# A change to a kernel

A Trainium2 kernel in Tile for eight cores. Each change is traced through the code before it is run; then its result is given, and at the end why.

## The inputs

From the reference program:

~~~python
kernel_name = 'mk_adaln_d1_jaxref_r8_479349'
_drawn_inputs = setup_float32
def setup_float32(seed: int=0):
    np.random.seed(seed)
    _w = jnp.asarray
    def _L0_attn_setup():
        import jax, jax.numpy as jnp
        import numpy as np
        B, S, H = (4, 256, 256)
        key = jax.random.key(0)
        k1, k2, k3 = jax.random.split(key, 3)
        xav_qkv = float(np.sqrt(6.0 / (H + 3 * H)))
        xav_out = float(np.sqrt(6.0 / (H + H)))
        return {'hidden_states': jax.random.normal(k1, (B, S, H), dtype=jnp.float32), 'w_qkv': jax.random.uniform(k2, (3 * H, H), minval=-xav_qkv, maxval=xav_qkv, dtype=jnp.float32), 'b_qkv': jnp.zeros((3 * H,), dtype=jnp.float32), 'w_out': jax.random.uniform(k3, (H, H), minval=-xav_out, maxval=xav_out, dtype=jnp.float32), 'b_out': jnp.zeros((H,), dtype=jnp.float32)}
    _L0_attn_in = _L0_attn_setup()
    def _L0_ffn_setup():
        import jax, jax.numpy as jnp
        import numpy as np
        GROUP_SIZE = 64
        def ternary_quant(w_fp32, g=GROUP_SIZE):
            w = w_fp32.astype(jnp.bfloat16)
            w_g = w.reshape(-1, g)
            scale = jnp.clip(jnp.mean(jnp.abs(w_g), axis=-1, keepdims=True), 1e-08, None)
            q = jnp.clip(jnp.round(w_g / scale), -1, 1)
            w_hat = (q * scale).reshape(w.shape)
            return w + jax.lax.stop_gradient(w_hat - w)
        def rms_norm(x):
            eps = jnp.finfo(x.dtype).eps.astype(jnp.float32)
            xf = x.astype(jnp.float32)
            inv = jax.lax.rsqrt(jnp.mean(xf * xf, axis=-1, keepdims=True) + eps)
            return (xf * inv).astype(x.dtype)
        key = jax.random.key(0)
        k1, k2, k3 = jax.random.split(key, 3)
        B, S, D = (2, 256, 256)
        H = 4 * D
        x = jax.random.normal(k1, (B, S, D), dtype=jnp.float32).astype(jnp.bfloat16)
        w_gate_up = jax.random.normal(k2, (2 * H, D), dtype=jnp.float32) * 0.02
        w_proj = jax.random.normal(k3, (D, H), dtype=jnp.float32) * 0.02
        return {'x': x, 'w_gate_up': w_gate_up, 'w_proj': w_proj}
    _L0_ffn_in = _L0_ffn_setup()
    _L0_c = _w((lambda *s: np.random.randn(*s).astype(np.float32) * 0.05)(2, 256))
    _L0_wmod = _w((lambda *s: np.random.randn(*s).astype(np.float32) * 0.05)(256, 6 * 256) * 256 ** (-0.5))
    _d = {'L0_attn_hidden_states': _L0_attn_in['hidden_states'], 'L0_attn_w_qkv': _L0_attn_in['w_qkv'], 'L0_attn_b_qkv': _L0_attn_in['b_qkv'], 'L0_attn_w_out': _L0_attn_in['w_out'], 'L0_attn_b_out': _L0_attn_in['b_out'], 'L0_ffn_w_gate_up': _L0_ffn_in['w_gate_up'], 'L0_ffn_w_proj': _L0_ffn_in['w_proj'], 'L0_c': _L0_c, 'L0_wmod': _L0_wmod}
    _x0 = _d['L0_attn_hidden_states']
    _d['L0_attn_hidden_states'] = jax.random.normal(jax.random.fold_in(jax.random.key(0), 1), (2, 512, 256), dtype=_x0.dtype)
    del _x0
    return _d
def setup_float32(seed=0):
    import zlib
    import numpy as np
    out = dict(_drawn_inputs(seed))
    spreads = {'L0_attn_b_qkv': (0.0, 0.333), 'L0_attn_b_out': (0.0, 0.338)}
    factors = {}
    for name, (base, spread) in spreads.items():
        noise = np.random.default_rng([zlib.crc32(name.encode()), seed]).standard_normal(out[name].shape)
        drawn = base * np.exp(spread * noise) if base else spread * noise
        out[name] = jnp.asarray(drawn.astype(out[name].dtype))
    for name, factor in factors.items():
        out[name] = (out[name] * factor).astype(out[name].dtype)
    return out
def setup_inputs():
    return {k: jnp.asarray(v).astype(jnp.bfloat16) for k, v in setup_float32(0).items()}
~~~

## The kernel

This version passes the check below.

~~~python
from contextlib import ExitStack
import concourse.bass as bass
from concourse import mybir
from concourse.libnrt import PhysicalAddress, get_dma_mask_from_physical, logical_to_physical_core_id
from concourse.masks import make_identity
BF = mybir.dt.bfloat16
F32 = mybir.dt.float32
I16 = mybir.dt.int16
ALU = mybir.AluOpType
AF = mybir.ActivationFunctionType
X = mybir.AxisListType.X
E = mybir.EngineType
def input_shard_spec():
    return {
        "L0_attn_hidden_states": ("core_a", None, None),
        "L0_c": ("core_a", None),
        "L0_ffn_w_gate_up": (("core_a", "core_b", "hbm"), None),
        "L0_ffn_w_proj": (None, ("core_a", "core_b", "hbm")),
    }
def kernel(tc, ins, outs):
    nc = tc.nc
    x, c = ins["L0_attn_hidden_states"], ins["L0_c"]
    wqkv, bqkv = ins["L0_attn_w_qkv"], ins["L0_attn_b_qkv"]
    wout, bout = ins["L0_attn_w_out"], ins["L0_attn_b_out"]
    wgu, wpj, wmod = ins["L0_ffn_w_gate_up"], ins["L0_ffn_w_proj"], ins["L0_wmod"]
    out = outs[0]
    T, V_, S_, G_, Y_ = nc.tensor, nc.vector, nc.scalar, nc.gpsimd, nc.sync
    with (
        tc.sbuf_pool(name="sb", bufs=1) as sb,
        tc.psum_pool(name="ps", bufs=1) as pp,
        ExitStack() as gather,
    ):
        def bank(b, dt=F32):
            return pp.tile([128, 512 if dt == F32 else 1024], dt, name="b%d" % b, tag="b%d" % b)
        def t(shape, dt, name):
            return sb.tile(shape, dt, name=name)
        x_all = t([128, 4, 256], BF, "x_all")
        wn = t([128, 768], BF, "wn")
        cT = t([128, 2], BF, "cT")
        wm = [t([128, 2, w], BF, "wm%d" % i) for i, w in enumerate((512, 256, 768))]
        wq = t([128, 6, 256], BF, "wq")
        wo = t([128, 2, 256], BF, "wo")
        brow = t([8, 128], BF, "brow")
        bq = t([128, 8], BF, "bq")
        ident = t([128, 128], BF, "ident")
        ones = t([128, 128], BF, "ones")
        epst = t([128, 2], F32, "epst")
        bones = t([128, 128], BF, "bones")
        c0011 = t([128, 4], F32, "c0011")
        dmy = t([128, 512], BF, "dmy")
        dps = [bank(7)]
        def warm(n, w=512):
            for _ in range(n):
                T.matmul(dps[0][:, 0:w], lhsT=dmy[:, 0:128], rhs=dmy[:, 0:w], start=True, stop=True)
        yn = t([128, 4, 256], BF, "yn")
        yf = [t([64, 4, 256], BF, "yf%d" % h) for h in range(2)]
        wmr = wmod[:, :].rearrange("(k p) n -> p k n", p=128)
        wqr = wqkv[:, :].rearrange("(j p) d -> p j d", p=128)
        xr = x[0, :, :].rearrange("(t p) d -> p t d", p=128)
        with tc.manual_schedule(engines={E.PE, E.DVE, E.Activation, E.Pool, E.SP}):
            Y_.dma_start(out=x_all[:, 0:2, :], in_=xr[:, 0:2, :])
            S_.dma_start(out=x_all[:, 2:4, :], in_=xr[:, 2:4, :])
            Y_.dma_start(out=cT[:], in_=c[0, :].rearrange("(k p) -> p k", p=128))
            S_.dma_start(out=wq[:, 0:4, :], in_=wqr[:, 0:4, :])
            Y_.dma_start(out=wm[0][:], in_=wmr[:, :, 0:512])
            Y_.dma_start(out=wm[1][:], in_=wmr[:, :, 512:768])
            Y_.dma_start(out=wn[:, 0:512].rearrange("p (a d) -> p a d", a=2), in_=wgu[:, :].rearrange("(a p) d -> p a d", p=128))
            Y_.dma_start(out=wo[:], in_=wout[:, :].rearrange("(j p) d -> p j d", p=128))
            Y_.dma_start(out=wq[:, 4:6, :], in_=wqr[:, 4:6, :])
            Y_.dma_start(out=wn[:, 512:768].rearrange("p (a d) -> p a d", a=2), in_=wpj[:, :].rearrange("(a p) d -> p a d", p=128))
            Y_.dma_start(out=wm[2][:], in_=wmr[:, :, 768:1536])
            S_.preload_act_table_set("natural_log_exp_and_others")
            V_.memset(dmy[:], 0.0)
            V_.memset(ones[:], 1.0)
            V_.memset(bones[:], 0.0)
            V_.memset(bones[0:64, 0:64], 1.0)
            V_.memset(bones[64:128, 64:128], 1.0)
            V_.memset(yn[:], 0.0)
            V_.memset(c0011[:, 0:2], 0.0)
            V_.memset(c0011[:, 2:4], 1.0)
            make_identity(nc, ident[:])
            G_.dma_start(out=brow[0:6, :], in_=bqkv[:].rearrange("(k p) -> k p", p=128))
            G_.dma_start(out=brow[6:8, :], in_=bout[:].rearrange("(k p) -> k p", p=128))
            G_.memset(epst[:, 0:1], 1e-5)
            G_.memset(epst[:, 1:2], 1.1920928955078125e-07)
            G_.memset(yf[0][:], 0.0)
            G_.memset(yf[1][:], 0.0)
            pid_pe = T.partition_id()
            warm(5)
            st = t([128, 4, 6], F32, "st")
            mv = t([128, 4, 2], F32, "mv")
            rs = t([128, 4], F32, "rs")
            n1 = t([128, 4, 256], BF, "n1")
            ce = t([128, 2], F32, "ce")
            sc = t([128, 2], BF, "sc")
            V_.bn_stats(st[:, 0, :], x_all[:, 0, :])
            V_.bn_stats(st[:, 1, :], x_all[:, 1, :])
            V_.bn_aggr(mv[:, 0, :], st[:, 0, :])
            V_.bn_aggr(mv[:, 1, :], st[:, 1, :])
            S_.activation(ce[:], cT[:], AF.Exp, scale=-1.0)
            S_.activation(ce[:], ce[:], AF.Ln, bias=1.0)
            S_.activation(ce[:], ce[:], AF.Exp, scale=-1.0)
            G_.tensor_tensor(sc[:], ce[:], cT[:], ALU.mult)
            V_.bn_stats(st[:, 2, :], x_all[:, 2, :])
            V_.bn_stats(st[:, 3, :], x_all[:, 3, :])
            V_.bn_aggr(mv[:, 2, :], st[:, 2, :])
            V_.bn_aggr(mv[:, 3, :], st[:, 3, :])
            for h in range(2):
                S_.activation(rs[:, 2 * h:2 * h + 2], mv[:, 2 * h:2 * h + 2, 1], AF.Ln, bias=epst[:, 0:1])
                S_.activation(rs[:, 2 * h:2 * h + 2], rs[:, 2 * h:2 * h + 2], AF.Exp, scale=-0.5)
            ap_ = bank(0)
            for m in range(2):
                for k in range(2):
                    T.matmul(ap_[:, m * 256:(m + 1) * 256], lhsT=wq[:, k, m * 128:(m + 1) * 128], rhs=wq[:, 2 + k, :], start=k == 0, stop=k == 1)
            As = t([128, 2, 256], BF, "As")
            S_.copy(As[:], ap_[:].rearrange("p (m d) -> p m d", m=2))
            tp, tpo = bank(2, BF), bank(3, BF)
            for i in range(4):
                V_.tensor_scalar(n1[:, i, :], x_all[:, i, :], mv[:, i, 0:1], rs[:, i:i + 1], ALU.subtract, ALU.mult)
            def ntr(i):
                for k in range(2):
                    T.transpose(tp[:, k * 512 + i * 128:k * 512 + (i + 1) * 128], n1[:, i, k * 128:(k + 1) * 128], ident[:])
            md = [t([128, 4], F32, "md%d" % b) for b in range(2)]
            mg1 = t([128, 2], F32, "mg1")
            gg = [t([128, 2], F32, "gg%d" % b) for b in range(2)]
            gs = [t([128, 2], F32, "gs%d" % b) for b in range(2)]
            gm = t([128, 2], F32, "gm")
            us = t([128, 2], F32, "us")
            c16 = t([128, 2], F32, "c16")
            sab = t([128, 2], BF, "sab")
            def mod(dst, w, n):
                for j in range(n):
                    for k in range(2):
                        T.matmul(dst[:, j:j + 1], lhsT=w[:, k, j * 128:(j + 1) * 128], rhs=sc[:, k:k + 1], start=k == 0, stop=k == 1)
            def sh(b, k):
                return md[b][:, k:k + 1]
            def scl(b, k):
                return md[b][:, 2 + k:3 + k]
            ntr(0)
            ntr(1)
            mp0 = bank(4)
            mod(mp0, wm[0], 4)
            ntr(2)
            for k in range(2):
                T.transpose(tpo[:, k * 128:(k + 1) * 128], n1[:].rearrange("p t d -> p (t d)")[:, bass.ds((pid_pe % 4) * 256 + k * 128, 128)], ident[:])
            upb = bank(1, BF)
            T.transpose(upb[:, 0:8], brow[:, :], ident[0:8, 0:8])
            ntr(3)
            ug = bank(5)
            mod(ug, wm[1], 2)
            hq = t([128, 2, 128], BF, "hq")
            V_.tensor_tensor(md[0][:], mp0[:, 0:4], c0011[:], ALU.add)
            V_.tensor_scalar(hq[:, 0, :], tpo[:, 0:128], scl(0, 0), sh(0, 0), ALU.mult, ALU.add)
            V_.tensor_scalar(hq[:, 1, :], tpo[:, 128:256], scl(0, 1), sh(0, 1), ALU.mult, ALU.add)
            S_.copy(bq[:], upb[:, 0:8])
            for m in range(2):
                for k in range(2):
                    T.matmul(ug[:, 2 + m:3 + m], lhsT=wq[:, 2 + k, m * 128:(m + 1) * 128], rhs=bq[:, k:k + 1], start=k == 0, stop=k == 1)
            nT = [t([128, 512], BF, "nT%d" % k) for k in range(2)]
            for k in range(2):
                S_.copy(nT[k][:], tp[:, k * 512:(k + 1) * 512])
            V_.tensor_scalar(gs[0][:], ug[:, 0:2], 0.0, 2.0, ALU.is_ge, ALU.mult)
            V_.tensor_copy(gg[0][:], ug[:, 0:2])
            V_.scalar_tensor_tensor(gm[:], gg[0][:], -1.0, gg[0][:], ALU.mult, ALU.max)
            V_.tensor_scalar(gm[:], gm[:], 0.25, None, ALU.max)
            V_.tensor_copy(us[:], ug[:, 2:4])
            G_.tensor_scalar(c16[:], md[0][:, 2:4], 0.0625, None, ALU.mult)
            G_.tensor_copy(sab[:], md[0][:, 0:2])
            V_.scalar_tensor_tensor(gg[0][:], gs[0][:], -1.0, gm[:], ALU.add, ALU.mult)
            absw = t([128, 768], BF, "absw")
            sgn = t([128, 768], BF, "sgn")
            sT = t([128, 768], BF, "sT")
            cmp = t([128, 768], BF, "cmp")
            wsh = t([128, 768], BF, "wsh")
            tqg = bank(6, BF)
            for a in range(2):
                for k in range(2):
                    T.transpose(tqg[:, k * 256 + a * 128:k * 256 + (a + 1) * 128], wn[:, a * 256 + k * 128:a * 256 + (k + 1) * 128], ident[:])
            S_.activation(absw[:, 0:512], tqg[:, 0:512], AF.Abs)
            qp = bank(0)
            for m in range(2):
                for k in range(2):
                    T.matmul(qp[:, m * 128:(m + 1) * 128], lhsT=As[:, k, m * 128:(m + 1) * 128], rhs=hq[:, k, :], start=k == 0, stop=k == 1)
            dga = t([128, 2, 128], BF, "dga")
            for k in range(2):
                V_.tensor_scalar(dga[:, k, :], ident[:], gg[0][:, k:k + 1], None, ALU.mult)
            qT = t([128, 2, 128], BF, "qT")
            for m in range(2):
                V_.tensor_scalar(qT[:, m, :], qp[:, m * 128:(m + 1) * 128], us[:, m:m + 1], c16[:, m:m + 1], ALU.add, ALU.mult)
            wtp = bank(1)
            for k in range(2):
                for j in range(2):
                    T.matmul(wtp[:, k * 256 + j * 128:k * 256 + (j + 1) * 128], lhsT=wo[:, j, k * 128:(k + 1) * 128], rhs=dga[:, j, :], start=True, stop=True)
            woT = t([128, 2, 256], BF, "woT")
            S_.copy(woT[:], wtp[:].rearrange("p (k o) -> p k o", k=2))
            sp_ = bank(3)
            for k in range(2):
                T.matmul(sp_[:], lhsT=qT[:, k, :], rhs=nT[k][:], start=k == 0, stop=k == 1)
            S_.activation(sgn[:, 0:512], tqg[:, 0:512], AF.Sign)
            ssg = bank(2)
            T.matmul(ssg[:], lhsT=bones[:], rhs=absw[:, 0:512], start=True, stop=True)
            nm = t([128, 1], F32, "nm")
            V_.tensor_reduce(nm[:], sp_[:], X, ALU.max, negate=True)
            V_.tensor_scalar(sT[:, 0:512], ssg[:], 1.0 / 64, 1e-8, ALU.mult, ALU.max)
            V_.scalar_tensor_tensor(cmp[:, 0:512], sT[:, 0:512], 0.5, absw[:, 0:512], ALU.mult, ALU.is_lt)
            tq2 = bank(5, BF)
            for a in range(2):
                T.transpose(tq2[:, a * 128:(a + 1) * 128], wn[:, 512 + a * 128:512 + (a + 1) * 128], ident[:])
            bp_ = bank(0)
            for m in range(2):
                for k in range(2):
                    T.matmul(bp_[:, m * 256:(m + 1) * 256], lhsT=wq[:, 4 + k, m * 128:(m + 1) * 128], rhs=woT[:, k, :], start=k == 0, stop=k == 1)
            Bs = t([128, 2, 256], BF, "Bs")
            Ph = [t([128, 256], BF, "P%d" % h) for h in range(2)]
            sm = t([128, 2], F32, "sm")
            for h in range(2):
                S_.activation(Ph[h][:], sp_[:, h * 256:(h + 1) * 256], AF.Exp, bias=nm[:], accum_out=sm[:, h:h + 1])
            mp1 = bank(7)
            mod(mp1, wm[2], 6)
            PT = [t([128, 256], BF, "PT%d" % h) for h in range(2)]
            ptp = [bank(1, BF), bank(4, BF)]
            for h in range(2):
                for i in range(2):
                    T.transpose(ptp[h][:, i * 128:(i + 1) * 128], Ph[h][:, i * 128:(i + 1) * 128], ident[:])
                S_.copy(PT[h][:], ptp[h][:, 0:256])
            V_.tensor_tensor(cmp[:, 0:512], cmp[:, 0:512], sgn[:, 0:512], ALU.mult)
            V_.tensor_tensor(wsh[:, 0:512], cmp[:, 0:512], sT[:, 0:512], ALU.mult)
            wallg = t([128, 8, 512], BF, "wallg")
            wallp = t([128, 8, 256], BF, "wallp")
            cc = gather.enter_context(tc.collective(replica_groups=[list(range(8))], shared_outs=[wallg[:], wallp[:]], sems=2))
            i0 = cc.remote_dma_broadcast_einops(wallg[:], wsh[:, 0:512], remote_sem=cc.sems[0], repeat="R p f -> S p R f")
            bb = bank(6)
            for k in range(2):
                T.matmul(bb[:, 0:256], lhsT=bq[:, 4 + k:5 + k].broadcast_to([128, 128]), rhs=woT[:, k, :], start=k == 0, stop=False)
            for k in range(2):
                T.matmul(bb[:, k * 128:(k + 1) * 128], lhsT=bq[:, 6 + k:7 + k].broadcast_to([128, 128]), rhs=dga[:, k, :], start=False, stop=False)
            T.matmul(bb[:, 0:256], lhsT=ident[:], rhs=x_all[:].rearrange("p t d -> p (t d)")[:, bass.ds((pid_pe % 4) * 256, 256)], start=False, stop=False)
            ct = [bank(2), bank(3)]
            for h in range(2):
                for c_ in range(2):
                    for i in range(2):
                        T.matmul(ct[c_][:, 0:128], lhsT=n1[:, 2 * h + i, c_ * 128:(c_ + 1) * 128], rhs=PT[h][:, i * 128:(i + 1) * 128], start=h == 0 and i == 0, stop=h == 1 and i == 1)
            S_.copy(Bs[:], bp_[:].rearrange("p (m d) -> p m d", m=2))
            cT_ = t([128, 2, 128], BF, "cT_")
            V_.tensor_scalar(cT_[:, 0, :], ct[0][:, 0:128], scl(0, 0), None, ALU.mult)
            S_.activation(cT_[:, 1, :], ct[1][:, 0:128], AF.Copy, scale=scl(0, 1))
            for k in range(2):
                T.matmul(bb[:, 0:256], lhsT=sab[:, k:k + 1].broadcast_to([128, 128]), rhs=Bs[:, k, :], start=False, stop=k == 1)
            op_ = bank(0)
            for k in range(2):
                T.matmul(op_[:, 0:256], lhsT=cT_[:, k, :], rhs=Bs[:, k, :], start=k == 0, stop=k == 1)
            xb = t([128, 256], F32, "xb")
            S_.copy(xb[:], bb[:, 0:256])
            rsum = t([128, 1], F32, "rsum")
            V_.tensor_tensor(rsum[:], sm[:, 0:1], sm[:, 1:2], ALU.add)
            V_.reciprocal(rsum[:], rsum[:])
            S_.activation(absw[:, 512:768], tq2[:, 0:256], AF.Abs)
            ss2 = bank(4)
            T.matmul(ss2[:, 0:256], lhsT=bones[:], rhs=absw[:, 512:768], start=True, stop=True)
            x2 = t([128, 256], F32, "x2")
            V_.scalar_tensor_tensor(x2[:], op_[:, 0:256], rsum[:], xb[:], ALU.mult, ALU.add)
            S_.copy(mg1[:], mp1[:, 4:6])
            S_.activation(sgn[:, 512:768], tq2[:, 0:256], AF.Sign)
            st2 = t([128, 6], F32, "st2")
            mv2 = t([128, 2], F32, "mv2")
            rs2 = t([128, 1], F32, "rs2")
            n2 = t([128, 256], BF, "n2")
            V_.bn_stats(st2[:], x2[:])
            V_.tensor_tensor(md[1][:], mp1[:, 0:4], c0011[:], ALU.add)
            V_.bn_aggr(mv2[:], st2[:])
            S_.activation(rs2[:], mv2[:, 1:2], AF.Ln, bias=epst[:, 0:1])
            S_.activation(rs2[:], rs2[:], AF.Exp, scale=-0.5)
            S_.preload_act_table_set("silu_and_others")
            V_.tensor_scalar(sT[:, 512:768], ss2[:, 0:256], 1.0 / 64, 1e-8, ALU.mult, ALU.max)
            dgb = t([128, 2, 128], BF, "dgb")
            G_.tensor_scalar(gs[1][:], mg1[:], 0.0, 2.0, ALU.is_ge, ALU.mult)
            G_.tensor_scalar(gs[1][:], gs[1][:], -1.0, None, ALU.add)
            G_.tensor_tensor(gg[1][:], mg1[:], gs[1][:], ALU.mult)
            G_.tensor_scalar(gg[1][:], gg[1][:], 0.25, None, ALU.max)
            G_.tensor_tensor(gg[1][:], gg[1][:], gs[1][:], ALU.mult)
            V_.tensor_scalar(n2[:], x2[:], mv2[:, 0:1], rs2[:], ALU.subtract, ALU.mult)
            V_.scalar_tensor_tensor(cmp[:, 512:768], sT[:, 512:768], 0.5, absw[:, 512:768], ALU.mult, ALU.is_lt)
            dps[0] = bank(1)
            warm(8)
            t2 = [bank(2, BF), bank(3, BF)]
            for k in range(2):
                T.transpose(t2[k][:, 0:128], n2[:, k * 128:(k + 1) * 128], ident[:])
            h2T = t([128, 2, 128], BF, "h2T")
            for k in range(2):
                V_.tensor_scalar(h2T[:, k, :], t2[k][:, 0:128], scl(1, k), sh(1, k), ALU.mult, ALU.add)
            V_.tensor_tensor(cmp[:, 512:768], cmp[:, 512:768], sgn[:, 512:768], ALU.mult)
            V_.tensor_tensor(wsh[:, 512:768], cmp[:, 512:768], sT[:, 512:768], ALU.mult)
            i1 = cc.remote_dma_broadcast_einops(wallp[:], wsh[:, 512:768], remote_sem=cc.sems[1], repeat="R p f -> S p R f")
            for k in range(2):
                G_.tensor_scalar(dgb[:, k, :], ident[:], gg[1][:, k:k + 1], None, ALU.mult)
            cc.wait_inc(cc.sems[0], i0, acquire=[wallg[:]])
            cc.wait_inc(cc.sems[1], i1, acquire=[wallp[:]])
            gather.close()
            GB = t([128, 256], F32, "GB")
            hid = t([128, 8, 128], BF, "hid")
            sg = t([128, 8, 128], F32, "sg")
            def gu(base, q, b):
                pt = bank(b)
                for j in (2 * q, 2 * q + 1):
                    for k in range(2):
                        T.matmul(pt[:, (j % 2) * 128:(j % 2 + 1) * 128], lhsT=wallg[:, base + j // 2, k * 256 + (j % 2) * 128:k * 256 + (j % 2 + 1) * 128], rhs=h2T[:, k, :], start=k == 0, stop=k == 1)
                return pt
            def pv(z):
                return z[:, 0:256].rearrange("p (j t) -> p j t", j=2)
            def act(q, gp, up):
                sl = slice(2 * q, 2 * q + 2)
                S_.activation(sg[:, sl, :], pv(gp), AF.Silu)
                V_.tensor_tensor(hid[:, sl, :], sg[:, sl, :], pv(up), ALU.mult)
            def ymm(q):
                for j in (2 * q, 2 * q + 1):
                    T.matmul(ssp[:, 0:128], lhsT=hid[:, j, :], rhs=hid[:, j, :], start=j == 0, stop=j == 7)
                for j in (2 * q, 2 * q + 1):
                    T.matmul(yy[:, 0:256], lhsT=hid[:, j, :], rhs=wallp[:, j, :], start=j == 0, stop=j == 7)
            gb0 = gu(0, 0, 0), gu(4, 0, 4)
            act(0, *gb0)
            gb1 = gu(0, 1, 5), gu(4, 1, 6)
            act(1, *gb1)
            gbp = bank(7)
            T.matmul(gbp[:, 0:256], lhsT=ones[:], rhs=dgb[:].rearrange("p a d -> p (a d)"), start=True, stop=True)
            S_.copy(GB[:], gbp[:, 0:256])
            yy, ssp = bank(1), bank(2)
            gb2 = gu(0, 2, 0), gu(4, 2, 4)
            act(2, *gb2)
            gb3 = gu(0, 3, 5), gu(4, 3, 6)
            act(3, *gb3)
            S_.preload_act_table_set("natural_log_exp_and_others")
            for q in range(4):
                ymm(q)
            dsc = t([128, 128], F32, "dsc")
            ms = t([128, 1], F32, "ms")
            V_.scalar_tensor_tensor(dsc[:], ssp[:, 0:128], 1.0, ident[:], ALU.mult, ALU.mult, accum_out=ms[:])
            rr = t([128, 1], F32, "rr")
            S_.activation(rr[:], ms[:], AF.Ln, bias=epst[:, 1:2], scale=1.0 / 1024)
            S_.activation(rr[:], rr[:], AF.Exp, scale=-0.5)
            yt = t([128, 256], F32, "yt")
            V_.tensor_tensor(yt[:], yy[:, 0:256], GB[:], ALU.mult)
            yo = t([128, 256], BF, "yo")
            V_.scalar_tensor_tensor(yo[:], yt[:], rr[:], x2[:], ALU.mult, ALU.add)
        outr = out[:, :, :].rearrange("b (r p) d -> b p r d", p=128)
        with tc.collective(replica_groups=[list(range(8))], shared_outs=[yn[:], yf[0][:], yf[1][:]], sems=3) as cc:
            sn, sf = cc.sems[0], cc.sems[1:3]
            for arm in tc.SwitchCoreId([E.Pool], n=256):
                rank = arm.logical % 8
                phys = [logical_to_physical_core_id(arm.logical - rank + r, arm.node_id_4, trn_type="TRN2") for r in range(8)]
                masks = [get_dma_mask_from_physical(p, phys[0]) for p in phys]
                to = PhysicalAddress.from_phys(phys[0], node_id=arm.node_id_4)
                to = dict(pid=to.pnc, routing_id=to.rid, dma_engine_mask=masks[rank])
                if rank < 4:
                    cc.remote_dma(yn[:, rank, :], yo[:], remote_sem=sn, **to)
                else:
                    for h in range(2):
                        cc.remote_dma(yf[h][:, rank - 4, :], yo[h * 64:(h + 1) * 64, :], remote_sem=sf[h], **to)
                if rank == 0:
                    cc.wait_inc(sn, sum(bin(m).count("1") for m in masks[0:4]), acquire=[yn[:]])
                    for h in range(2):
                        cc.wait_inc(sf[h], sum(bin(m).count("1") for m in masks[4:8]), acquire=[yf[h][:]])
        nc.sync.dma_start(out=outr[0], in_=yn[:])
        nc.scalar.dma_start(out=outr[1][0:64], in_=yf[0][:])
        nc.sync.dma_start(out=outr[1][64:128], in_=yf[1][:])
~~~

## The check

Each version is built for the chip and then run in the instruction-level simulator with its race detector on. The run must end, and the outputs must be finite and agree with the reference within bounds. A version can fail by a data race, a semaphore race, a deadlock, NaN or inf, wrong values, a read of memory that it has not written, or a refusal by the build. The simulator fills memory that was never written with NaN and refuses most reads of bytes that still belong to an earlier tile. Tile gives a tile its slot at its first write; tiles of one tag take their slots in the order in which the code first writes them, while other ready work may be reordered; a deadlock over slots is found when the kernel is built.

## Change 1, to the kernel above

~~~diff
--- before.py
+++ after.py
@@ -46,13 +46,13 @@
         ones = t([128, 128], BF, "ones")
         epst = t([128, 2], F32, "epst")
         bones = t([128, 128], BF, "bones")
-        c0011 = t([128, 4], F32, "c0011")
+        c0011 = t([128, 6], F32, "c0011")
         dmy = t([128, 512], BF, "dmy")
         dps = [bank(7)]
         def warm(n, w=512):
             for _ in range(n):
                 T.matmul(dps[0][:, 0:w], lhsT=dmy[:, 0:128], rhs=dmy[:, 0:w], start=True, stop=True)
-        yn = t([128, 4, 256], BF, "yn")
+        yn = t([128, 3, 256], BF, "yn")
         yf = [t([64, 4, 256], BF, "yf%d" % h) for h in range(2)]
         wmr = wmod[:, :].rearrange("(k p) n -> p k n", p=128)
         wqr = wqkv[:, :].rearrange("(j p) d -> p j d", p=128)
@@ -76,7 +76,7 @@
             V_.memset(bones[0:64, 0:64], 1.0)
             V_.memset(bones[64:128, 64:128], 1.0)
             V_.memset(yn[:], 0.0)
-            V_.memset(c0011[:, 0:2], 0.0)
+            V_.memset(c0011[:], 0.0)
             V_.memset(c0011[:, 2:4], 1.0)
             make_identity(nc, ident[:])
             G_.dma_start(out=brow[0:6, :], in_=bqkv[:].rearrange("(k p) -> k p", p=128))
@@ -120,12 +120,11 @@
             def ntr(i):
                 for k in range(2):
                     T.transpose(tp[:, k * 512 + i * 128:k * 512 + (i + 1) * 128], n1[:, i, k * 128:(k + 1) * 128], ident[:])
-            md = [t([128, 4], F32, "md%d" % b) for b in range(2)]
-            mg1 = t([128, 2], F32, "mg1")
-            gg = [t([128, 2], F32, "gg%d" % b) for b in range(2)]
+            md = [t([128, 4], F32, "md0"), t([128, 6], F32, "md1")]
             gs = [t([128, 2], F32, "gs%d" % b) for b in range(2)]
-            gm = t([128, 2], F32, "gm")
-            us = t([128, 2], F32, "us")
+            gm = [t([128, 2], F32, "gm%d" % b) for b in range(2)]
+            gg = [t([128, 2], F32, "gg0"), t([128, 2], BF, "gg1")]
+            ugs = t([128, 4], F32, "ugs")
             c16 = t([128, 2], F32, "c16")
             sab = t([128, 2], BF, "sab")
             def mod(dst, w, n):
@@ -136,6 +135,10 @@
                 return md[b][:, k:k + 1]
             def scl(b, k):
                 return md[b][:, 2 + k:3 + k]
+            def gate(b, raw):
+                G_.tensor_scalar(gs[b][:], raw, 0.0, 0.5, ALU.is_ge, ALU.subtract)
+                G_.tensor_scalar(gm[b][:], raw, 0.25, 2.0, ALU.abs_max, ALU.mult)
+                G_.tensor_tensor(gg[b][:], gs[b][:], gm[b][:], ALU.mult)
             ntr(0)
             ntr(1)
             mp0 = bank(4)
@@ -143,92 +146,88 @@
             ntr(2)
             for k in range(2):
                 T.transpose(tpo[:, k * 128:(k + 1) * 128], n1[:].rearrange("p t d -> p (t d)")[:, bass.ds((pid_pe % 4) * 256 + k * 128, 128)], ident[:])
+            ntr(3)
             upb = bank(1, BF)
             T.transpose(upb[:, 0:8], brow[:, :], ident[0:8, 0:8])
-            ntr(3)
             ug = bank(5)
             mod(ug, wm[1], 2)
-            hq = t([128, 2, 128], BF, "hq")
-            V_.tensor_tensor(md[0][:], mp0[:, 0:4], c0011[:], ALU.add)
-            V_.tensor_scalar(hq[:, 0, :], tpo[:, 0:128], scl(0, 0), sh(0, 0), ALU.mult, ALU.add)
-            V_.tensor_scalar(hq[:, 1, :], tpo[:, 128:256], scl(0, 1), sh(0, 1), ALU.mult, ALU.add)
-            S_.copy(bq[:], upb[:, 0:8])
+            hq = [t([128, 128], BF, "hq%d" % k) for k in range(2)]
+            V_.tensor_tensor(md[0][:], mp0[:, 0:4], c0011[:, 0:4], ALU.add)
+            V_.tensor_scalar(hq[0][:], tpo[:, 0:128], scl(0, 0), sh(0, 0), ALU.mult, ALU.add)
+            V_.tensor_copy(bq[:], upb[:, 0:8])
+            V_.tensor_scalar(hq[1][:], tpo[:, 128:256], scl(0, 1), sh(0, 1), ALU.mult, ALU.add)
             for m in range(2):
                 for k in range(2):
                     T.matmul(ug[:, 2 + m:3 + m], lhsT=wq[:, 2 + k, m * 128:(m + 1) * 128], rhs=bq[:, k:k + 1], start=k == 0, stop=k == 1)
             nT = [t([128, 512], BF, "nT%d" % k) for k in range(2)]
             for k in range(2):
                 S_.copy(nT[k][:], tp[:, k * 512:(k + 1) * 512])
-            V_.tensor_scalar(gs[0][:], ug[:, 0:2], 0.0, 2.0, ALU.is_ge, ALU.mult)
-            V_.tensor_copy(gg[0][:], ug[:, 0:2])
-            V_.scalar_tensor_tensor(gm[:], gg[0][:], -1.0, gg[0][:], ALU.mult, ALU.max)
-            V_.tensor_scalar(gm[:], gm[:], 0.25, None, ALU.max)
-            V_.tensor_copy(us[:], ug[:, 2:4])
+            V_.tensor_copy(ugs[:], ug[:, 0:4])
             G_.tensor_scalar(c16[:], md[0][:, 2:4], 0.0625, None, ALU.mult)
             G_.tensor_copy(sab[:], md[0][:, 0:2])
-            V_.scalar_tensor_tensor(gg[0][:], gs[0][:], -1.0, gm[:], ALU.add, ALU.mult)
-            absw = t([128, 768], BF, "absw")
-            sgn = t([128, 768], BF, "sgn")
-            sT = t([128, 768], BF, "sT")
-            cmp = t([128, 768], BF, "cmp")
-            wsh = t([128, 768], BF, "wsh")
+            gate(0, ugs[:, 0:2])
+            qp = bank(0)
+            for m in range(2):
+                for k in range(2):
+                    T.matmul(qp[:, m * 128:(m + 1) * 128], lhsT=As[:, k, m * 128:(m + 1) * 128], rhs=hq[k][:], start=k == 0, stop=k == 1)
+            qT = [t([128, 128], BF, "qT%d" % m) for m in range(2)]
+            for m in range(2):
+                V_.tensor_scalar(qT[m][:], qp[:, m * 128:(m + 1) * 128], ugs[:, 2 + m:3 + m], c16[:, m:m + 1], ALU.add, ALU.mult)
+            absw = [t([128, w], BF, "absw%d" % i) for i, w in enumerate((512, 256))]
+            sgn = [t([128, w], BF, "sgn%d" % i) for i, w in enumerate((512, 256))]
+            sT = [t([128, w], BF, "sT%d" % i) for i, w in enumerate((512, 256))]
+            cmp = [t([128, w], BF, "cmp%d" % i) for i, w in enumerate((512, 256))]
+            wsh = [t([128, w], BF, "wsh%d" % i) for i, w in enumerate((512, 256))]
             tqg = bank(6, BF)
             for a in range(2):
                 for k in range(2):
                     T.transpose(tqg[:, k * 256 + a * 128:k * 256 + (a + 1) * 128], wn[:, a * 256 + k * 128:a * 256 + (k + 1) * 128], ident[:])
-            S_.activation(absw[:, 0:512], tqg[:, 0:512], AF.Abs)
-            qp = bank(0)
-            for m in range(2):
-                for k in range(2):
-                    T.matmul(qp[:, m * 128:(m + 1) * 128], lhsT=As[:, k, m * 128:(m + 1) * 128], rhs=hq[:, k, :], start=k == 0, stop=k == 1)
+            S_.activation(absw[0][:], tqg[:, 0:512], AF.Abs)
+            S_.activation(sgn[0][:], tqg[:, 0:512], AF.Sign)
             dga = t([128, 2, 128], BF, "dga")
             for k in range(2):
                 V_.tensor_scalar(dga[:, k, :], ident[:], gg[0][:, k:k + 1], None, ALU.mult)
-            qT = t([128, 2, 128], BF, "qT")
-            for m in range(2):
-                V_.tensor_scalar(qT[:, m, :], qp[:, m * 128:(m + 1) * 128], us[:, m:m + 1], c16[:, m:m + 1], ALU.add, ALU.mult)
+            sp_ = bank(3)
+            for k in range(2):
+                T.matmul(sp_[:], lhsT=qT[k][:], rhs=nT[k][:], start=k == 0, stop=k == 1)
             wtp = bank(1)
             for k in range(2):
                 for j in range(2):
                     T.matmul(wtp[:, k * 256 + j * 128:k * 256 + (j + 1) * 128], lhsT=wo[:, j, k * 128:(k + 1) * 128], rhs=dga[:, j, :], start=True, stop=True)
+            ssg = bank(2)
+            T.matmul(ssg[:], lhsT=bones[:], rhs=absw[0][:], start=True, stop=True)
+            nm = t([128, 1], F32, "nm")
+            V_.tensor_reduce(nm[:], sp_[:], X, ALU.max, negate=True)
+            V_.tensor_scalar(sT[0][:], ssg[:], 1.0 / 64, 1e-8, ALU.mult, ALU.max)
+            V_.scalar_tensor_tensor(cmp[0][:], sT[0][:], 0.5, absw[0][:], ALU.mult, ALU.is_lt)
             woT = t([128, 2, 256], BF, "woT")
             S_.copy(woT[:], wtp[:].rearrange("p (k o) -> p k o", k=2))
-            sp_ = bank(3)
-            for k in range(2):
-                T.matmul(sp_[:], lhsT=qT[:, k, :], rhs=nT[k][:], start=k == 0, stop=k == 1)
-            S_.activation(sgn[:, 0:512], tqg[:, 0:512], AF.Sign)
-            ssg = bank(2)
-            T.matmul(ssg[:], lhsT=bones[:], rhs=absw[:, 0:512], start=True, stop=True)
-            nm = t([128, 1], F32, "nm")
-            V_.tensor_reduce(nm[:], sp_[:], X, ALU.max, negate=True)
-            V_.tensor_scalar(sT[:, 0:512], ssg[:], 1.0 / 64, 1e-8, ALU.mult, ALU.max)
-            V_.scalar_tensor_tensor(cmp[:, 0:512], sT[:, 0:512], 0.5, absw[:, 0:512], ALU.mult, ALU.is_lt)
             tq2 = bank(5, BF)
             for a in range(2):
                 T.transpose(tq2[:, a * 128:(a + 1) * 128], wn[:, 512 + a * 128:512 + (a + 1) * 128], ident[:])
+            mp1 = bank(7)
+            mod(mp1, wm[2], 6)
             bp_ = bank(0)
             for m in range(2):
                 for k in range(2):
                     T.matmul(bp_[:, m * 256:(m + 1) * 256], lhsT=wq[:, 4 + k, m * 128:(m + 1) * 128], rhs=woT[:, k, :], start=k == 0, stop=k == 1)
             Bs = t([128, 2, 256], BF, "Bs")
-            Ph = [t([128, 256], BF, "P%d" % h) for h in range(2)]
-            sm = t([128, 2], F32, "sm")
-            for h in range(2):
-                S_.activation(Ph[h][:], sp_[:, h * 256:(h + 1) * 256], AF.Exp, bias=nm[:], accum_out=sm[:, h:h + 1])
-            mp1 = bank(7)
-            mod(mp1, wm[2], 6)
+            P = t([128, 512], BF, "P")
+            S_.activation(P[:], sp_[:], AF.Exp, bias=nm[:])
+            S_.copy(Bs[:], bp_[:].rearrange("p (m d) -> p m d", m=2))
             PT = [t([128, 256], BF, "PT%d" % h) for h in range(2)]
             ptp = [bank(1, BF), bank(4, BF)]
             for h in range(2):
                 for i in range(2):
-                    T.transpose(ptp[h][:, i * 128:(i + 1) * 128], Ph[h][:, i * 128:(i + 1) * 128], ident[:])
-                S_.copy(PT[h][:], ptp[h][:, 0:256])
-            V_.tensor_tensor(cmp[:, 0:512], cmp[:, 0:512], sgn[:, 0:512], ALU.mult)
-            V_.tensor_tensor(wsh[:, 0:512], cmp[:, 0:512], sT[:, 0:512], ALU.mult)
+                    T.transpose(ptp[h][:, i * 128:(i + 1) * 128], P[:, (2 * h + i) * 128:(2 * h + i + 1) * 128], ident[:])
+            V_.tensor_copy(PT[1][:], ptp[1][:, 0:256])
+            S_.copy(PT[0][:], ptp[0][:, 0:256])
+            V_.tensor_tensor(cmp[0][:], cmp[0][:], sgn[0][:], ALU.mult)
+            V_.tensor_tensor(wsh[0][:], cmp[0][:], sT[0][:], ALU.mult)
             wallg = t([128, 8, 512], BF, "wallg")
             wallp = t([128, 8, 256], BF, "wallp")
             cc = gather.enter_context(tc.collective(replica_groups=[list(range(8))], shared_outs=[wallg[:], wallp[:]], sems=2))
-            i0 = cc.remote_dma_broadcast_einops(wallg[:], wsh[:, 0:512], remote_sem=cc.sems[0], repeat="R p f -> S p R f")
+            i0 = cc.remote_dma_broadcast_einops(wallg[:], wsh[0][:], remote_sem=cc.sems[0], repeat="R p f -> S p R f")
             bb = bank(6)
             for k in range(2):
                 T.matmul(bb[:, 0:256], lhsT=bq[:, 4 + k:5 + k].broadcast_to([128, 128]), rhs=woT[:, k, :], start=k == 0, stop=False)
@@ -236,112 +235,104 @@
                 T.matmul(bb[:, k * 128:(k + 1) * 128], lhsT=bq[:, 6 + k:7 + k].broadcast_to([128, 128]), rhs=dga[:, k, :], start=False, stop=False)
             T.matmul(bb[:, 0:256], lhsT=ident[:], rhs=x_all[:].rearrange("p t d -> p (t d)")[:, bass.ds((pid_pe % 4) * 256, 256)], start=False, stop=False)
             ct = [bank(2), bank(3)]
-            for h in range(2):
-                for c_ in range(2):
-                    for i in range(2):
-                        T.matmul(ct[c_][:, 0:128], lhsT=n1[:, 2 * h + i, c_ * 128:(c_ + 1) * 128], rhs=PT[h][:, i * 128:(i + 1) * 128], start=h == 0 and i == 0, stop=h == 1 and i == 1)
-            S_.copy(Bs[:], bp_[:].rearrange("p (m d) -> p m d", m=2))
-            cT_ = t([128, 2, 128], BF, "cT_")
-            V_.tensor_scalar(cT_[:, 0, :], ct[0][:, 0:128], scl(0, 0), None, ALU.mult)
-            S_.activation(cT_[:, 1, :], ct[1][:, 0:128], AF.Copy, scale=scl(0, 1))
+            for c_ in range(2):
+                for i in (2, 3, 0, 1):
+                    T.matmul(ct[c_][:, 0:128], lhsT=n1[:, i, c_ * 128:(c_ + 1) * 128], rhs=PT[i // 2][:, (i % 2) * 128:(i % 2 + 1) * 128], start=i == 2, stop=i == 1)
+            S_.activation(absw[1][:], tq2[:, 0:256], AF.Abs)
+            S_.activation(sgn[1][:], tq2[:, 0:256], AF.Sign)
+            cT_ = [t([128, 128], BF, "cT_%d" % k) for k in range(2)]
+            V_.tensor_scalar(cT_[0][:], ct[0][:, 0:128], scl(0, 0), None, ALU.mult)
+            S_.activation(cT_[1][:], ct[1][:, 0:128], AF.Copy, scale=scl(0, 1))
             for k in range(2):
                 T.matmul(bb[:, 0:256], lhsT=sab[:, k:k + 1].broadcast_to([128, 128]), rhs=Bs[:, k, :], start=False, stop=k == 1)
+            rp = bank(4)
+            for i in range(4):
+                T.matmul(rp[:, 0:1], lhsT=PT[i // 2][:, (i % 2) * 128:(i % 2 + 1) * 128], rhs=ones[:, 0:1], start=i == 0, stop=i == 3)
             op_ = bank(0)
             for k in range(2):
-                T.matmul(op_[:, 0:256], lhsT=cT_[:, k, :], rhs=Bs[:, k, :], start=k == 0, stop=k == 1)
+                T.matmul(op_[:, 0:256], lhsT=cT_[k][:], rhs=Bs[:, k, :], start=k == 0, stop=k == 1)
+            ss2 = bank(1)
+            T.matmul(ss2[:, 0:256], lhsT=bones[:], rhs=absw[1][:], start=True, stop=True)
             xb = t([128, 256], F32, "xb")
             S_.copy(xb[:], bb[:, 0:256])
             rsum = t([128, 1], F32, "rsum")
-            V_.tensor_tensor(rsum[:], sm[:, 0:1], sm[:, 1:2], ALU.add)
-            V_.reciprocal(rsum[:], rsum[:])
-            S_.activation(absw[:, 512:768], tq2[:, 0:256], AF.Abs)
-            ss2 = bank(4)
-            T.matmul(ss2[:, 0:256], lhsT=bones[:], rhs=absw[:, 512:768], start=True, stop=True)
+            V_.reciprocal(rsum[:], rp[:, 0:1])
+            V_.tensor_tensor(md[1][:], mp1[:, 0:6], c0011[:], ALU.add)
+            gate(1, md[1][:, 4:6])
             x2 = t([128, 256], F32, "x2")
             V_.scalar_tensor_tensor(x2[:], op_[:, 0:256], rsum[:], xb[:], ALU.mult, ALU.add)
-            S_.copy(mg1[:], mp1[:, 4:6])
-            S_.activation(sgn[:, 512:768], tq2[:, 0:256], AF.Sign)
             st2 = t([128, 6], F32, "st2")
             mv2 = t([128, 2], F32, "mv2")
             rs2 = t([128, 1], F32, "rs2")
-            n2 = t([128, 256], BF, "n2")
             V_.bn_stats(st2[:], x2[:])
-            V_.tensor_tensor(md[1][:], mp1[:, 0:4], c0011[:], ALU.add)
             V_.bn_aggr(mv2[:], st2[:])
+            gbp = bank(3)
+            for k in range(2):
+                T.matmul(gbp[:, k * 128:(k + 1) * 128], lhsT=gg[1][:, k:k + 1].broadcast_to([128, 128]), rhs=ident[:], start=True, stop=True)
+            GB = t([128, 256], F32, "GB")
+            S_.copy(GB[:], gbp[:, 0:256])
             S_.activation(rs2[:], mv2[:, 1:2], AF.Ln, bias=epst[:, 0:1])
             S_.activation(rs2[:], rs2[:], AF.Exp, scale=-0.5)
+            n2 = t([128, 256], BF, "n2")
+            V_.tensor_scalar(sT[1][:], ss2[:, 0:256], 1.0 / 64, 1e-8, ALU.mult, ALU.max)
+            V_.tensor_scalar(n2[:], x2[:], mv2[:, 0:1], rs2[:], ALU.subtract, ALU.mult)
+            V_.scalar_tensor_tensor(cmp[1][:], sT[1][:], 0.5, absw[1][:], ALU.mult, ALU.is_lt)
+            dps[0] = bank(7)
+            warm(7)
+            t2 = [bank(2, BF), bank(4, BF)]
+            for k in range(2):
+                T.transpose(t2[k][:, 0:128], n2[:, k * 128:(k + 1) * 128], ident[:])
+            h2T = [t([128, 128], BF, "h2T%d" % k) for k in range(2)]
+            V_.tensor_scalar(h2T[0][:], t2[0][:, 0:128], scl(1, 0), sh(1, 0), ALU.mult, ALU.add)
+            S_.activation(h2T[1][:], t2[1][:, 0:128], AF.Identity, scale=scl(1, 1), bias=sh(1, 1))
             S_.preload_act_table_set("silu_and_others")
-            V_.tensor_scalar(sT[:, 512:768], ss2[:, 0:256], 1.0 / 64, 1e-8, ALU.mult, ALU.max)
-            dgb = t([128, 2, 128], BF, "dgb")
-            G_.tensor_scalar(gs[1][:], mg1[:], 0.0, 2.0, ALU.is_ge, ALU.mult)
-            G_.tensor_scalar(gs[1][:], gs[1][:], -1.0, None, ALU.add)
-            G_.tensor_tensor(gg[1][:], mg1[:], gs[1][:], ALU.mult)
-            G_.tensor_scalar(gg[1][:], gg[1][:], 0.25, None, ALU.max)
-            G_.tensor_tensor(gg[1][:], gg[1][:], gs[1][:], ALU.mult)
-            V_.tensor_scalar(n2[:], x2[:], mv2[:, 0:1], rs2[:], ALU.subtract, ALU.mult)
-            V_.scalar_tensor_tensor(cmp[:, 512:768], sT[:, 512:768], 0.5, absw[:, 512:768], ALU.mult, ALU.is_lt)
-            dps[0] = bank(1)
-            warm(8)
-            t2 = [bank(2, BF), bank(3, BF)]
-            for k in range(2):
-                T.transpose(t2[k][:, 0:128], n2[:, k * 128:(k + 1) * 128], ident[:])
-            h2T = t([128, 2, 128], BF, "h2T")
-            for k in range(2):
-                V_.tensor_scalar(h2T[:, k, :], t2[k][:, 0:128], scl(1, k), sh(1, k), ALU.mult, ALU.add)
-            V_.tensor_tensor(cmp[:, 512:768], cmp[:, 512:768], sgn[:, 512:768], ALU.mult)
-            V_.tensor_tensor(wsh[:, 512:768], cmp[:, 512:768], sT[:, 512:768], ALU.mult)
-            i1 = cc.remote_dma_broadcast_einops(wallp[:], wsh[:, 512:768], remote_sem=cc.sems[1], repeat="R p f -> S p R f")
-            for k in range(2):
-                G_.tensor_scalar(dgb[:, k, :], ident[:], gg[1][:, k:k + 1], None, ALU.mult)
+            V_.tensor_tensor(cmp[1][:], cmp[1][:], sgn[1][:], ALU.mult)
+            V_.tensor_tensor(wsh[1][:], cmp[1][:], sT[1][:], ALU.mult)
+            i1 = cc.remote_dma_broadcast_einops(wallp[:], wsh[1][:], remote_sem=cc.sems[1], repeat="R p f -> S p R f")
             cc.wait_inc(cc.sems[0], i0, acquire=[wallg[:]])
             cc.wait_inc(cc.sems[1], i1, acquire=[wallp[:]])
             gather.close()
-            GB = t([128, 256], F32, "GB")
-            hid = t([128, 8, 128], BF, "hid")
-            sg = t([128, 8, 128], F32, "sg")
+            hid = [t([128, 2, 128], BF, "hid%d" % q) for q in range(4)]
+            sg = [t([128, 2, 128], F32, "sg%d" % q) for q in range(4)]
             def gu(base, q, b):
                 pt = bank(b)
                 for j in (2 * q, 2 * q + 1):
                     for k in range(2):
-                        T.matmul(pt[:, (j % 2) * 128:(j % 2 + 1) * 128], lhsT=wallg[:, base + j // 2, k * 256 + (j % 2) * 128:k * 256 + (j % 2 + 1) * 128], rhs=h2T[:, k, :], start=k == 0, stop=k == 1)
+                        T.matmul(pt[:, (j % 2) * 128:(j % 2 + 1) * 128], lhsT=wallg[:, base + j // 2, k * 256 + (j % 2) * 128:k * 256 + (j % 2 + 1) * 128], rhs=h2T[k][:], start=k == 0, stop=k == 1)
                 return pt
             def pv(z):
                 return z[:, 0:256].rearrange("p (j t) -> p j t", j=2)
-            def act(q, gp, up):
-                sl = slice(2 * q, 2 * q + 2)
-                S_.activation(sg[:, sl, :], pv(gp), AF.Silu)
-                V_.tensor_tensor(hid[:, sl, :], sg[:, sl, :], pv(up), ALU.mult)
+            for q, (b0, b1) in enumerate(((0, 1), (3, 5), (6, 7), (0, 1))):
+                gp, up = gu(0, q, b0), gu(4, q, b1)
+                S_.activation(sg[q][:], pv(gp), AF.Silu)
+                V_.tensor_tensor(hid[q][:], sg[q][:], pv(up), ALU.mult)
+            S_.preload_act_table_set("abs_reciprocal_sqrt_and_small")
+            yy, ssp = bank(4), bank(2)
+            def gram(q):
+                for j in range(2):
+                    T.matmul(ssp[:, 0:128], lhsT=hid[q][:, j, :], rhs=hid[q][:, j, :], start=q + j == 0, stop=q + j == 4)
             def ymm(q):
-                for j in (2 * q, 2 * q + 1):
-                    T.matmul(ssp[:, 0:128], lhsT=hid[:, j, :], rhs=hid[:, j, :], start=j == 0, stop=j == 7)
-                for j in (2 * q, 2 * q + 1):
-                    T.matmul(yy[:, 0:256], lhsT=hid[:, j, :], rhs=wallp[:, j, :], start=j == 0, stop=j == 7)
-            gb0 = gu(0, 0, 0), gu(4, 0, 4)
-            act(0, *gb0)
-            gb1 = gu(0, 1, 5), gu(4, 1, 6)
-            act(1, *gb1)
-            gbp = bank(7)
-            T.matmul(gbp[:, 0:256], lhsT=ones[:], rhs=dgb[:].rearrange("p a d -> p (a d)"), start=True, stop=True)
-            S_.copy(GB[:], gbp[:, 0:256])
-            yy, ssp = bank(1), bank(2)
-            gb2 = gu(0, 2, 0), gu(4, 2, 4)
-            act(2, *gb2)
-            gb3 = gu(0, 3, 5), gu(4, 3, 6)
-            act(3, *gb3)
-            S_.preload_act_table_set("natural_log_exp_and_others")
-            for q in range(4):
-                ymm(q)
+                for j in range(2):
+                    T.matmul(yy[:, 0:256], lhsT=hid[q][:, j, :], rhs=wallp[:, 2 * q + j, :], start=q + j == 0, stop=q + j == 4)
+            gram(0)
+            gram(1)
+            gram(2)
+            ymm(0)
+            gram(3)
+            ymm(1)
+            ymm(2)
+            ymm(3)
             dsc = t([128, 128], F32, "dsc")
             ms = t([128, 1], F32, "ms")
             V_.scalar_tensor_tensor(dsc[:], ssp[:, 0:128], 1.0, ident[:], ALU.mult, ALU.mult, accum_out=ms[:])
             rr = t([128, 1], F32, "rr")
-            S_.activation(rr[:], ms[:], AF.Ln, bias=epst[:, 1:2], scale=1.0 / 1024)
-            S_.activation(rr[:], rr[:], AF.Exp, scale=-0.5)
+            S_.activation(rr[:], ms[:], AF.Abs_reciprocal_sqrt, bias=epst[:, 1:2], scale=1.0 / 1024)
             yt = t([128, 256], F32, "yt")
             V_.tensor_tensor(yt[:], yy[:, 0:256], GB[:], ALU.mult)
             yo = t([128, 256], BF, "yo")
             V_.scalar_tensor_tensor(yo[:], yt[:], rr[:], x2[:], ALU.mult, ALU.add)
         outr = out[:, :, :].rearrange("b (r p) d -> b p r d", p=128)
+        nc.sync.dma_start(out=outr[0][:, 0, :], in_=yo[:])
         with tc.collective(replica_groups=[list(range(8))], shared_outs=[yn[:], yf[0][:], yf[1][:]], sems=3) as cc:
             sn, sf = cc.sems[0], cc.sems[1:3]
             for arm in tc.SwitchCoreId([E.Pool], n=256):
@@ -350,15 +341,15 @@
                 masks = [get_dma_mask_from_physical(p, phys[0]) for p in phys]
                 to = PhysicalAddress.from_phys(phys[0], node_id=arm.node_id_4)
                 to = dict(pid=to.pnc, routing_id=to.rid, dma_engine_mask=masks[rank])
-                if rank < 4:
-                    cc.remote_dma(yn[:, rank, :], yo[:], remote_sem=sn, **to)
-                else:
+                if 0 < rank < 4:
+                    cc.remote_dma(yn[:, rank - 1, :], yo[:], remote_sem=sn, **to)
+                elif rank >= 4:
                     for h in range(2):
                         cc.remote_dma(yf[h][:, rank - 4, :], yo[h * 64:(h + 1) * 64, :], remote_sem=sf[h], **to)
                 if rank == 0:
-                    cc.wait_inc(sn, sum(bin(m).count("1") for m in masks[0:4]), acquire=[yn[:]])
+                    cc.wait_inc(sn, sum(bin(m).count("1") for m in masks[1:4]), acquire=[yn[:]])
                     for h in range(2):
                         cc.wait_inc(sf[h], sum(bin(m).count("1") for m in masks[4:8]), acquire=[yf[h][:]])
-        nc.sync.dma_start(out=outr[0], in_=yn[:])
+        nc.sync.dma_start(out=outr[0][:, 1:4, :], in_=yn[:])
         nc.scalar.dma_start(out=outr[1][0:64], in_=yf[0][:])
         nc.sync.dma_start(out=outr[1][64:128], in_=yf[1][:])
~~~

### Trace

1. Hunks in order.
- `c0011` goes from 4 to 6 columns, `yn` from 4 to 3 blocks, and the memsets change to match.
- `mg1`, `us` and the single `gm` go. `gm[b]`, bf16 `gg[1]`, `ugs`, a 6-wide `md[1]` and a Pool helper `gate` come.
- `ntr(3)` precedes `upb`. `hq`, `qT`, `absw`, `sgn`, `sT`, `cmp`, `wsh`, `cT_`, `h2T`, `hid`, `sg` split into tiles.
- `sp_` precedes `wtp`; `mp1` precedes `bp_`. One `P` replaces two; `rp` (bank 4) replaces `accum_out`.
- `ss2` moves to bank 1, `gbp` to bank 3, `warm(7)` to bank 7, `t2` to banks 2 and 4.
- The gate/up banks become (0,1),(3,5),(6,7),(0,1), with `yy` on 4 and `ssp` on 2. `gram`/`ymm` are interleaved; the last norm uses `Abs_reciprocal_sqrt`.
- Rank 0 stores `yo` itself; ranks 1-3 send to `yn[:, rank - 1, :]`; the `sn` count uses `masks[1:4]`.

2. Constants. `V_.memset(c0011[:], 0.0)` and then `[:, 2:4]` = 1.0 give 0,0,1,1,0,0. `md[0]` adds `c0011[:, 0:4]`, as before. `md[1]` adds all six to `mp1[:, 0:6]`: shift, scale+1, raw gate. `mod(mp1, wm[2], 6)` writes all six columns, so every column read is written.

3. `gate`. First op: (raw>=0)-0.5 = ±0.5. Second: max(|raw|,0.25)*2. Product: ±max(|raw|,0.25). For raw = -0.1 this gives -0.25; the old (0-1)*0.25 is also -0.25. For raw = 0 both give +0.25. The operands are `ugs` and `md[1]`, both SBUF, so Pool never touches PSUM. Does Pool accept `ALU.abs_max`? The Trainium skill does not say; a small risk stays.

4. `ugs` takes `ug[:, 0:4]`. Columns 0:2 come from `mod(ug, wm[1], 2)`, columns 2:4 from the `bq` matmuls, all written earlier in the code. Each column's group closes before the next starts, so a `start` that clears the bank's written-bits hurts no open group. The later columns leave the data of 0:2 standing, as the Trainium skill's PSUM page says that only bits are cleared. `bq` is now copied by VectorE from `upb`, before the matmuls that use it.

5. Bank reuse with one slot per tag, each predecessor's last reader against the successor's first write in the code:
- b0: `ap_` (As copy), `qp` (qT), `bp_` (Bs copy, now before the transposes), `op_` (x2), q0, q3.
- b1: `upb` (bq), `wtp` (woT), `ptp[0]` (PT[0]), `ss2` (sT[1]), q0 up, q3 up.
- b2: `tp` (nT), `ssg` (sT[0]), `ct[0]` (cT_[0]), `t2[0]` (h2T[0]), `ssp`.
- b3: `tpo` (hq), `sp_` (nm, P), `ct[1]` (cT_[1]), `gbp` (GB), q1.
- b4: `mp0` (md[0]), `ptp[1]` (PT[1]), `rp` (reciprocal), `t2[1]` (h2T[1]), `yy`.
- b5: `ug` (ugs), `tq2` (absw[1], sgn[1]), q1 up.
- b6: `tqg` (absw[0], sgn[0]), `bb` (xb), q2.
- b7: warm, `mp1` (md[1]), warm, q2 up.
Every last reader precedes the next first write in the text, so the slot waits all point backwards.

6. Can the fixed engine orders close a cycle? PE's `gbp` waits for Pool's `gate(1)`, which waits for `md[1]` on VectorE, which waits for `mp1` and for `rsum` ahead of it, which waits for `rp`. PE issues `rp` and `mp1` before `gbp`. ScalarE's `GB` precedes `rs2`; `gbp` does not need `rs2`. Pool's `i0` sits ahead of `gate(1)` and needs `wsh[0]`, which VectorE writes before `cT_[0]`. All edges run backwards in the text; no cycle.

7. Softmax. `P` is exp over 512 columns with one bias `nm`. Transpose (h,i) takes columns (2h+i)*128. h=0,i=0 reads 0:128; h=1,i=1 reads 384:512. `ct` runs i = 2,3,0,1 with `PT[i // 2]`, `start` at 2, `stop` at 1: one group per bank. `rp` multiplies `PT` (keys by queries) by `ones[:, 0:1]`, giving one sum per query on the query's partition, which is what `x2` needs. The sum now uses bf16-rounded P, the same values as the numerator. This closes.

8. `bb` keeps one `start`, at its first matmul, covering columns 0:256; all later ones add, and the last has `stop` at k=1. `Bs` is copied before those. No other group opens on bank 6 while `bb`'s is open.

9. `gbp`: out[m,n] = sum over p of gg[p]*ident[p,n] = gg[n], on every row. Both operands are bf16. The old route rounded the gate to bf16 in `dgb`, so values agree. The two halves are complete groups.

10. `h2T[1]` on ScalarE: Identity(scale*in+bias) equals mult then add. The Trainium skill's ScalarE page puts identity in every table set, so it is available before the silu preload. Its scale and bias are fp32 columns of `md[1]` in SBUF.

11. MLP loop. q=0: hidden blocks 0,1 from `wallg` entries 0 and 4. q=2: entries 2 and 6. q=3: 3 and 7, on banks 0 and 1 after `sg[0]` and `hid[0]` were written. `gram` starts at q+j=0, only (0,0); it stops at q+j=4, only (3,1). `ymm` likewise, with `wallp[:, 2 * q + j, :]` going 0..7. `ssp` and `yy` are on separate banks, so interleaving clears nothing.

12. The table load. `abs_reciprocal_sqrt_and_small` is preloaded after the four Silu calls; only `rr` follows on ScalarE inside the schedule. `Abs_reciprocal_sqrt` of ms/1024 + eps equals exp(-0.5*ln(...)) for a positive argument. Whether that set name and function are accepted is not printed, and the Trainium skill warns only about `Rsqrt` and `Reciprocal`. This stays open as a build risk.

13. VectorE operands: `x2` has `op_` in PSUM and `xb` in SBUF; `hid` has `sg` in SBUF and `up` in PSUM; `yt` has `yy` and SBUF `GB`. None takes two PSUM tensors. Removed names (`sm`, `mg1`, `us`, `dgb`) have no reader left.

14. Output. Ranks 1,2,3 write `yn` blocks 0,1,2; the final store sends these to rows r = 1:4. The wait sums mask bits for exactly the three senders, so no increment is missing or surplus. `sf` is unchanged. Rank 0 sends nothing and only waits. The early store covers r = 0, disjoint from 1:4, and reads `yo` after its write through Tile's dependency.

15. Do the other cores spoil row 0? They now store their own finite `yo` there instead of zeros. In the passing code they stored zeros over the whole `out`, so a shared `out` would already have been overwritten; the result must be core 0's unless the cores' outputs were added, for which nothing printed speaks.

16. Weighing: no wrong index, count, bank or order was found. The riskiest new access is bank 4 (`ptp[1]`, `rp`, `t2[1]`, `yy`), closed by `V_.reciprocal(rsum[:], rp[:, 0:1])` standing ahead of the transposes into `t2[1]`. What remains is acceptance of `abs_max` on Pool and of the new table set; a refusal is the leading way to fail. The forecast is a pass.

Verdict before the run: it passes the check (chance of passing: 83 in 100).

### Result

The version was refused by the build.

~~~text
AssertionError: tensor_scalar on nc.gpsimd: op0=abs_max and op1=mult must each be one of bypass, add, subtract, mult, max, min, is_equal, is_gt, is_ge, is_le, is_lt, the Pool engine's TENSOR_SCALAR op set (neuron-cc: NCC_IXCG966 "Instruction engine check failed (Pool)"; a bit-vector op pair is a Vector-engine-only form there, NCC_IBIR766). not_equal and the bit-vector ops run on nc.vector.tensor_scalar; divide, pow, mod and abs_max on neither engine's tensor_scalar
~~~

## Trying a fix

Step 3 doubted exactly this: in `gate`, the second `G_.tensor_scalar` pairs op0=abs_max with op1=mult, and the message bars abs_max from Pool and Vector alike. Both gates share the line. Only |raw| needs another route: `raw` times `gs[b]`, as the kernel before the change already did on Pool.

~~~diff
--- before.py
+++ after.py
@@ -138,5 +138,6 @@
             def gate(b, raw):
                 G_.tensor_scalar(gs[b][:], raw, 0.0, 0.5, ALU.is_ge, ALU.subtract)
-                G_.tensor_scalar(gm[b][:], raw, 0.25, 2.0, ALU.abs_max, ALU.mult)
+                G_.tensor_tensor(gm[b][:], raw, gs[b][:], ALU.mult)
+                G_.tensor_scalar(gm[b][:], gm[b][:], 0.125, 4.0, ALU.max, ALU.mult)
                 G_.tensor_tensor(gg[b][:], gs[b][:], gm[b][:], ALU.mult)
             ntr(0)
~~~

The product is 0.5*|raw|; max with 0.125 and times 4 gives 2*max(|raw|, 0.25), and the last product with plus or minus 0.5 restores the signed gate. Both op0=max and op1=mult are on the printed list. One more Pool instruction on the same partitions adds no tile and no backward wait. The refusal may have hidden another, chiefly of the new activation table set, but a pass is likelier. Chance of passing: 82 in 100.

The patched version was refused by the build.

~~~text
ValueError: After the barrier signal I-509 (kernel.py:337), a core can reach the end of the program without waiting for the barrier (by arm 4 of any switch_core_id). On that path, issue one of the tc.collective's transfers or signals, or call its wait_entry_barrier.
~~~

### A second try, on top of the first

The abs_max fault is gone; another that it hid now shows. After barrier signal I-509 (kernel.py:337, likely the second `tc.collective`) a core can reach the end without the barrier wait, by arm 4 of a switch. Sends stand only under `0 < rank < 4` and `rank >= 4`; the change took rank 0 out of `rank < 4`. Its arm, probably numbered 4 by another core numbering, keeps only `cc.wait_inc`, which executes nothing. It needs a transfer or `wait_entry_barrier`, whose required `synchronizes` has no printed use. A transfer has: rank 0 sends `yo` to a spare fourth block of `yn`. The local store stays; `(rank - 1) % 4` leaves ranks 1-3 in blocks 0-2, the count takes `masks[0:4]`, and the final store reads `yn[:, 0:3, :]`.

~~~diff
--- before.py
+++ after.py
@@ -53,5 +53,5 @@
             for _ in range(n):
                 T.matmul(dps[0][:, 0:w], lhsT=dmy[:, 0:128], rhs=dmy[:, 0:w], start=True, stop=True)
-        yn = t([128, 3, 256], BF, "yn")
+        yn = t([128, 4, 256], BF, "yn")
         yf = [t([64, 4, 256], BF, "yf%d" % h) for h in range(2)]
         wmr = wmod[:, :].rearrange("(k p) n -> p k n", p=128)
@@ -343,14 +343,14 @@
                 to = PhysicalAddress.from_phys(phys[0], node_id=arm.node_id_4)
                 to = dict(pid=to.pnc, routing_id=to.rid, dma_engine_mask=masks[rank])
-                if 0 < rank < 4:
-                    cc.remote_dma(yn[:, rank - 1, :], yo[:], remote_sem=sn, **to)
+                if rank < 4:
+                    cc.remote_dma(yn[:, (rank - 1) % 4, :], yo[:], remote_sem=sn, **to)
                 elif rank >= 4:
                     for h in range(2):
                         cc.remote_dma(yf[h][:, rank - 4, :], yo[h * 64:(h + 1) * 64, :], remote_sem=sf[h], **to)
                 if rank == 0:
-                    cc.wait_inc(sn, sum(bin(m).count("1") for m in masks[1:4]), acquire=[yn[:]])
+                    cc.wait_inc(sn, sum(bin(m).count("1") for m in masks[0:4]), acquire=[yn[:]])
                     for h in range(2):
                         cc.wait_inc(sf[h], sum(bin(m).count("1") for m in masks[4:8]), acquire=[yf[h][:]])
-        nc.sync.dma_start(out=outr[0][:, 1:4, :], in_=yn[:])
+        nc.sync.dma_start(out=outr[0][:, 1:4, :], in_=yn[:, 0:3, :])
         nc.scalar.dma_start(out=outr[1][0:64], in_=yf[0][:])
         nc.sync.dma_start(out=outr[1][64:128], in_=yf[1][:])
~~~

Every arm now issues a transfer, so every path meets the barrier, as in the passing kernel. Four senders fill four disjoint blocks, and the count covers exactly those four masks. The acquire covers all of `yn`, so the store of blocks 0 to 2 waits for it. The spare block costs 512 bytes per partition, as before the change. What remains is a fault still hidden, such as values or the new table set. Chance of passing: 85 in 100.

The patched version passed the check.

The pass confirms that the build takes the rewritten `gate`, the new table set and rank 0's send; the patched version was not run on a chip. The two tries together cure both faults but give up the smaller `yn` and the send saved: the fourth block of `yn` is never read. "a transfer or `wait_entry_barrier`" leaves out the signals that the message also allows, and no printed line shows `synchronizes`. By the message, a call of `wait_entry_barrier` on rank 0's arm would also meet the requirement.

## Why change 1 failed

What an engine accepts is decided per op: op0 and op1 of a Pool `tensor_scalar` must each be in the set that the first message prints. The old lines kept to `is_ge`, `mult`, `add` and `max`. By the second message, each core's path must also meet the collective's entry barrier through a transfer, a signal or the explicit wait; rank 0's old send did so. The failing version was never built, so nothing of it reaches a chip.

The trace in hindsight. Step 3 worked the arithmetic of `gate` correctly and asked "Does Pool accept `ALU.abs_max`?", but closed with "a small risk stays". Step 16 ranked a refusal as the leading way to fail, yet the verdict put the chance of passing at 83 in 100. The legality of a new ALU op on Pool was treated as probable without any support.

The printed code gave a warning: the earlier kernel built the magnitude on Pool by multiplying with the sign, or on VectorE by `scalar_tensor_tensor` with -1.0 and `ALU.max`. `abs_max` appears nowhere there. This raises the doubt; the op set itself comes from the message.

Step 12's other doubt, `abs_reciprocal_sqrt_and_small`, did not materialise: the patched version keeps that table set and passed.

Step 14 says that rank 0 "only waits", which is not exact, since `cc.wait_inc` executes nothing by default. The trace followed the counts and the blocks but did not ask what takes rank 0 through the collective's entry barrier once its send is gone. The first try's result shows that this was a second fault, which the refusal of `abs_max` had hidden.

To carry over. When a change moves arithmetic to a Pool `tensor_scalar`, check op0 and op1 each against Pool's op set; `abs_max` is outside it, and by the message outside VectorE's `tensor_scalar` too, while a magnitude can be built from a sign multiply and `max`. When a change takes away a core's last send in a collective, check what still takes that core through the entry barrier.
